# A change to a kernel

A Trainium2 kernel in raw Bass. Each change is traced through the code before it is run; then its result is given, and at the end why.

## The kernel

This version passes the check below.

~~~python
import concourse.bass as bass
from concourse import mybir
from contextlib import ExitStack
F32 = mybir.dt.float32
BF16 = mybir.dt.bfloat16
F16 = mybir.dt.float16
ALU = mybir.AluOpType
ACT = mybir.ActivationFunctionType
def lstm_then_gru_residual(nc, x, cond, Wx, Wh, b, W_z, U_z, C_z, b_z, W_r, U_r, C_r, b_r, W, U, C, b_h, out):
    N, T, D = x.shape
    P = 128
    assert D == P and Wx.shape[1] == 4 * P and T % 4 == 0 and 4 * N == P
    NG = 4
    L = NG * N
    TG = P // N
    Q = T // TG
    NP = T // 2
    LAG = 3
    FILL = 320
    FILL_C = 384
    BUSY = 4
    x_groups = x.rearrange("b (q t) d -> q t b d", t=TG)
    out_groups = out.rearrange("b (q t) d -> q t b d", t=TG)
    ctx = ExitStack()
    with ctx:
        def sb(name, shape, dt=F32):
            return ctx.enter_context(nc.sbuf_tensor(name, shape, dt))
        def bank(name):
            return ctx.enter_context(nc.psum_tensor(name, [P, 512], F32))
        def sem(name):
            return ctx.enter_context(nc.semaphore(name))
        ident = sb("ident", [P, P])
        x_rows = sb("x_rows", [P, Q, D])
        cond_rows = sb("cond_rows", [N, D])
        X2 = sb("X2", [P, T * N])
        condT = sb("condT", [P, N])
        x_half = sb("x_half", [P, P])
        x_first = sb("x_first", [P, P])
        Wx_raw = sb("Wx_raw", [P, NG * P])
        Wh_raw = sb("Wh_raw", [P, NG * P])
        Wx_s = sb("Wx_s", [P, NG * P])
        condT_half = sb("condT_half", [P, N])
        Wh_part = sb("Wh_part", [P, 3, NG * P], BF16)
        Wh_left = sb("Wh_left", [P, 1, NG * P])
        gW_raw = sb("gW_raw", [P, 3, P])
        gU_raw = sb("gU_raw", [P, 3, P])
        gC = sb("gC", [P, 3, P])
        gW = sb("gW", [P, 3, P])
        gU = sb("gU", [P, 3, P])
        gb = sb("gb", [P, 3])
        V_rh = sb("V_rh", [P, 2, 2, N])
        V_z = sb("V_z", [P, 2, N])
        b_cols = sb("b_cols", [P, NG])
        b_wide = sb("b_wide", [P, TG, NG, N])
        gates = sb("gates", [P, 2, 5 * N])
        vu = sb("vu", [P, 2, 2 * N])
        th = sb("th", [P, 2, N])
        H = sb("H", [P, 4 * N])
        H_part = sb("H_part", [P, 2, 2, N], F16)
        X1 = sb("X1", [P, 4 * N])
        G = sb("G", [P, 8 * N])
        tr = sb("tr", [P, 2, N])
        tz = sb("tz", [P, 2, N])
        hh = sb("hh", [P, 2, N])
        RH = sb("RH", [P, 2, N])
        An = sb("An", [P, 2, N])
        Pz = sb("Pz", [P, 2, N])
        y_rows = sb("y_rows", [P, D])
        warm = sb("warm", [P, 1])
        busy = sb("busy", [P, 1], BF16)
        lstm_ps = [bank("lstm_ps0"), bank("lstm_ps1")]
        rh_ps = [bank("rh_ps0"), bank("rh_ps1")]
        z_ps = [bank("z_ps0"), bank("z_ps1")]
        xT_ps = [rh_ps[0], z_ps[0], z_ps[1]]
        idle_ps = bank("idle_ps")
        XT_GROUPS = [(0, 1), (1, 4), (4, 8)]
        y_ps = bank("y_ps")
        cond_ps = y_ps
        x0_in = sem("x0_in")
        x_in = sem("x_in")
        cond_in = sem("cond_in")
        wx_in = sem("wx_in")
        wh_in = sem("wh_in")
        b_in = sem("b_in")
        gw_in = sem("gw_in")
        gu_in = sem("gu_in")
        gc_in = sem("gc_in")
        gb_in = sem("gb_in")
        ident_zero = sem("ident_zero")
        ident_ready = sem("ident_ready")
        opened = sem("opened")
        x_first_ready = sem("x_first_ready")
        first_seeded = sem("first_seeded")
        xT_ready = sem("xT_ready")
        condT_ps_ready = sem("condT_ps_ready")
        x2_ready = sem("x2_ready")
        condT_ready = sem("condT_ready")
        wx_ready = sem("wx_ready")
        wh_step = sem("wh_step")
        wh_left_ready = sem("wh_left_ready")
        wh_ready = sem("wh_ready")
        b_ready = sem("b_ready")
        gw_ready = sem("gw_ready")
        gu_ready = sem("gu_ready")
        v_ps_ready = sem("v_ps_ready")
        v_ready = sem("v_ready")
        lstm_seeded = sem("lstm_seeded")
        gru_seeded = sem("gru_seeded")
        warm_zero = sem("warm_zero")
        busy_zero = sem("busy_zero")
        c_ready = sem("c_ready")
        h_hi_ready = sem("h_hi_ready")
        h_ready = sem("h_ready")
        h_lo_ready = sem("h_lo_ready")
        g_ready = sem("g_ready")
        lstm_pre = sem("lstm_pre")
        gates_ready = sem("gates_ready")
        vu_ready = sem("vu_ready")
        th_ready = sem("th_ready")
        r_pre = sem("r_pre")
        z_pre = sem("z_pre")
        r_ready = sem("r_ready")
        z_ready = sem("z_ready")
        rh_ready = sem("rh_ready")
        hh_pre = sem("hh_pre")
        hh_ready = sem("hh_ready")
        pz_ready = sem("pz_ready")
        x1_ready = sem("x1_ready")
        x1_used = sem("x1_used")
        yx_done = sem("yx_done")
        yT_ready = sem("yT_ready")
        y_rows_ready = sem("y_rows_ready")
        out_done = sem("out_done")
        block = ctx.enter_context(nc.Block())
        def gate_cols(k, g):
            return lstm_ps[k % 2][:, :].rearrange("p (t w) -> p t w", t=TG)[:, :, g * N:(g + 1) * N]
        def r_cols(g):
            return rh_ps[g // 2 % 2][:, g % 2 * 2 * N:g % 2 * 2 * N + N]
        def hh_cols(g):
            return rh_ps[g // 2 % 2][:, g % 2 * 2 * N + N:g % 2 * 2 * N + 2 * N]
        def z_cols(g):
            return z_ps[g // 2 % 2][:, g % 2 * N:g % 2 * N + N]
        def b_over_group(g):
            return b_cols[:, g:g + 1].rearrange("p (a b) -> p a b", a=1).to_broadcast([P, TG, N])
        def gate_scale(g):
            return 0.5 if g < 3 else 1.0
        def run_slots(slot):
            for t in range(T + LAG):
                slot(t)
        @block.sync
        def _(sp):
            sp.dma_start(x_rows[:, 0, :], x_groups[0]).then_inc(x0_in, 16)
            sp.dma_start(Wx_raw[:, :], Wx).then_inc(wx_in, 16)
            sp.dma_start(Wh_raw[:, :], Wh).then_inc(wh_in, 16)
            for j in range(TG):
                sp.dma_start(x_rows[j * N:(j + 1) * N, 1:Q, :],
                             x.rearrange("b (q t) d -> t b q d", t=TG)[j, :, 1:Q, :]).then_inc(x_in, 16)
            for j, w in enumerate((C_r, C_z, C)):
                sp.dma_start(gC[:, j, :], w).then_inc(gc_in, 16)
            for j, w in enumerate((b_r, b_z, b_h)):
                sp.dma_start(gb[:, j:j + 1], w.rearrange("(d a) -> d a", a=1)).then_inc(gb_in, 16)
            for j, w in enumerate((W_r, W_z, W)):
                sp.dma_start(gW_raw[:, j, :], w).then_inc(gw_in, 16)
            with sp.Fori(0, Q) as q:
                sp.wait_ge(y_rows_ready, q + 1)
                sp.dma_start(out_groups[bass.ds(q, 1)], y_rows[:, :]).then_inc(out_done, 16)
            sp.wait_ge(out_done, 16 * Q)
        @block.gpsimd
        def _(pool):
            nc.gpsimd.memset(ident[:, :], 0.0).then_inc(ident_zero, 1)
            pool.wait_ge(ident_zero, 1)
            nc.gpsimd.affine_select(out=ident[:, :], in_=ident[:, :], compare_op=ALU.not_equal, fill=1.0,
                                    base=0, pattern=[[-1, P]], channel_multiplier=1).then_inc(ident_ready, 1)
            for j, w in enumerate((U_r, U_z, U)):
                pool.dma_start(gU_raw[:, j, :], w).then_inc(gu_in, 16)
            pool.wait_ge(b_in, 16)
            for g in range(NG):
                nc.gpsimd.tensor_scalar(b_wide[:, :, g, :], b_over_group(g), gate_scale(g), None,
                                        ALU.mult).then_inc(b_ready, 1)
            pool.wait_ge(wh_step, 4)
            nc.gpsimd.tensor_tensor(Wh_part[:, 2, 2 * P:], Wh_left[:, 0, 2 * P:], Wh_part[:, 1, 2 * P:],
                                    ALU.subtract).then_inc(wh_ready, 1)
            def slot(t):
                if t % 2 == 0 and 2 <= t <= T:
                    p = t // 2 - 1
                    pool.wait_ge(h_ready, 2 * p + 2)
                    if p in (0, 2, 8):
                        pool.wait_ge(x2_ready, 1 + (p > 0) + (p > 2))
                    if p >= 2:
                        pool.wait_ge(x1_used, p - 1)
                        pool.wait_ge(yx_done, p // 2)
                    c = 2 * p % 4 * N
                    nc.gpsimd.tensor_tensor(X1[:, c:c + 2 * N], X2[:, p * 2 * N:(p + 1) * 2 * N],
                                            H[:, c:c + 2 * N], ALU.add).then_inc(x1_ready, 1)
            run_slots(slot)
        @block.scalar
        def _(act):
            act.dma_start(b_cols[:, :], b.rearrange("(g d) -> d g", g=NG),
                          allow_slow_non_contiguous=True).then_inc(b_in, 16)
            act.dma_start(cond_rows[:, :], cond).then_inc(cond_in, 16)
            act.wait_ge(warm_zero, 1)
            nc.scalar.activation(warm[:, :], warm[:, :], ACT.Tanh)
            def seed_lstm(k):
                nc.scalar.copy(lstm_ps[k % 2][:, :], b_wide[:, :, :, :].rearrange("p t g n -> p (t g n)")
                               ).then_inc(lstm_seeded, 1)
            def seed_gru(p):
                nc.scalar.copy(rh_ps[p % 2][:, 0:4 * N], V_rh[:, :, :, :].rearrange("p t g n -> p (t g n)")
                               ).then_inc(gru_seeded, 1)
                nc.scalar.copy(z_ps[p % 2][:, 0:2 * N], V_z[:, :, :].rearrange("p t n -> p (t n)")
                               ).then_inc(gru_seeded, 1)
            act.wait_ge(xT_ready, 1)
            nc.scalar.mul(x_half[:, :], xT_ps[0][:, 0:P], 0.5).then_inc(x_first_ready, 1)
            nc.scalar.copy(x_first[:, :], xT_ps[0][:, 0:P]).then_inc(x_first_ready, 1)
            act.wait_ge(condT_ps_ready, 1)
            nc.scalar.mul(condT_half[:, :], cond_ps[:, 0:N], 0.5).then_inc(condT_ready, 1)
            nc.scalar.copy(condT[:, :], cond_ps[:, 0:N]).then_inc(condT_ready, 1)
            def x2_copy(i):
                a, e = XT_GROUPS[i]
                act.wait_ge(xT_ready, i + 1)
                nc.scalar.mul(X2[:, a * P:e * P], xT_ps[i][:, 0:(e - a) * P], 2.0).then_inc(x2_ready, 1)
            act.wait_ge(wh_left_ready, 1)
            nc.scalar.copy(Wh_part[:, 1, 0:3 * P], Wh_left[:, 0, 0:3 * P]).then_inc(wh_step, 1)
            act.wait_ge(wh_left_ready, 2)
            nc.scalar.copy(Wh_part[:, 1, 3 * P:], Wh_left[:, 0, 3 * P:]).then_inc(wh_step, 1)
            def slot(t):
                g = t - LAG
                if t < T:
                    act.wait_ge(lstm_pre, t + 1)
                    nc.scalar.activation(gates[:, t % 2, 0:L], lstm_ps[t // TG % 2][:, t % TG * L:(t % TG + 1) * L],
                                         ACT.Tanh).then_inc(gates_ready, 1)
                if g >= 0:
                    act.wait_ge(r_pre, g + 1)
                    nc.scalar.activation(tr[:, g % 2, :], r_cols(g), ACT.Tanh).then_inc(r_ready, 1)
                if t < T:
                    act.wait_ge(c_ready, t + 2)
                    nc.scalar.activation(th[:, t % 2, :], gates[:, (t + 1) % 2, L:L + N], ACT.Tanh,
                                         scale=0.5).then_inc(th_ready, 1)
                if g >= 0:
                    act.wait_ge(z_pre, g + 1)
                    nc.scalar.activation(tz[:, g % 2, :], z_cols(g), ACT.Tanh).then_inc(z_ready, 1)
                    act.wait_ge(hh_pre, g + 1)
                    nc.scalar.activation(hh[:, g % 2, :], hh_cols(g), ACT.Tanh).then_inc(hh_ready, 1)
                if t == 0:
                    x2_copy(0)
                if t < 2:
                    x2_copy(t + 1)
                if t == 0:
                    act.wait_ge(b_ready, NG)
                    act.wait_ge(opened, 2)
                    seed_lstm(1)
                if t == 1:
                    act.wait_ge(v_ready, 3)
                    act.wait_ge(opened, 5)
                    seed_gru(0)
                if t == 2:
                    act.wait_ge(opened, 6)
                if t % 2 == 0 and 2 <= t < T:
                    if t >= 4:
                        act.wait_ge(hh_ready, t - 2)
                    seed_gru(t // 2)
                if t % TG == TG - 1 and t // TG + 2 < Q:
                    act.wait_ge(gates_ready, t + 1)
                    seed_lstm(t // TG + 2)
            run_slots(slot)
        @block.vector
        def _(dve):
            nc.vector.memset(busy[:, :], 0.0).then_inc(busy_zero, 1)
            nc.vector.memset(warm[:, :], 0.0).then_inc(warm_zero, 1)
            nc.vector.memset(gates[:, 0, L:L + N], 0.0).then_inc(c_ready, 1)
            nc.vector.memset(G[:, 7 * N:8 * N], 0.0).then_inc(g_ready, 1)
            def lstm_weights(dst, raw, arrived, ready):
                dve.wait_ge(arrived, 16)
                nc.vector.tensor_scalar(dst[:, 0:3 * P], raw[:, 0:3 * P], 0.25, None, ALU.mult).then_inc(ready, 1)
                nc.vector.tensor_scalar(dst[:, 3 * P:], raw[:, 3 * P:], 0.5, None, ALU.mult).then_inc(ready, 1)
            dve.wait_ge(b_in, 16)
            dve.wait_ge(opened, 1)
            for g in range(NG):
                nc.vector.tensor_scalar(gate_cols(0, g).rearrange("p t n -> p t n"), b_over_group(g), gate_scale(g), None,
                                        ALU.mult).then_inc(first_seeded, 1)
            lstm_weights(Wx_s, Wx_raw, wx_in, wx_ready)
            dve.wait_ge(c_ready, 1)
            dve.wait_ge(wh_in, 16)
            for c, e, f in ((0, 3 * P, 0.25), (3 * P, 4 * P, 0.5)):
                nc.vector.tensor_scalar(Wh_part[:, 0, c:e], Wh_raw[:, c:e], f, None, ALU.mult).then_inc(wh_step, 1)
            for j, (c, e, f) in enumerate(((0, 3 * P, 0.25), (3 * P, 4 * P, 0.5))):
                dve.wait_ge(wh_step, j + 1)
                nc.vector.scalar_tensor_tensor(out=Wh_left[:, 0, c:e], in0=Wh_raw[:, c:e], scalar=f,
                                               in1=Wh_part[:, 0, c:e], op0=ALU.mult,
                                               op1=ALU.subtract).then_inc(wh_left_ready, 1)
            def v_setup():
                dve.wait_ge(gb_in, 48)
                dve.wait_ge(v_ps_ready, 1)
                for g, dst in enumerate((V_rh[:, :, 0, :], V_z[:, :, :], V_rh[:, :, 1, :])):
                    nc.vector.tensor_scalar(dst, cond_ps[:, 128 + g * N:128 + (g + 1) * N]
                                            .rearrange("p (a n) -> p a n", a=1).to_broadcast([P, 2, N]),
                                            gb[:, g:g + 1], 0.5 if g < 2 else 1.0,
                                            ALU.add, ALU.mult).then_inc(v_ready, 1)
            def stt(out_, in0, scalar, in1, op0, op1):
                return nc.vector.scalar_tensor_tensor(out=out_, in0=in0, scalar=scalar, in1=in1, op0=op0, op1=op1)
            def slot(t):
                g = t - LAG
                b_, gb_ = t % 2, g % 2
                hc, gc, gp = t % 4 * N, g % 8 * N, (g - 1) % 8 * N
                if t < T:
                    dve.wait_ge(gates_ready, t + 1)
                    stt(vu[:, b_, :], gates[:, b_, 0:2 * N], 1.0, gates[:, b_, 3 * N:5 * N],
                        ALU.add, ALU.mult).then_inc(vu_ready, 1)
                if t < T:
                    dve.wait_ge(vu_ready, t + 1)
                    stt(gates[:, 1 - b_, L:L + N], vu[:, b_, N:2 * N], 0.5, vu[:, b_, 0:N],
                        ALU.mult, ALU.add).then_inc(c_ready, 1)
                if g >= 0:
                    dve.wait_ge(r_ready, g + 1)
                    stt(RH[:, gb_, :], tr[:, gb_, :], 1.0, G[:, gp:gp + N], ALU.add, ALU.mult).then_inc(rh_ready, 1)
                if t == 0:
                    dve.wait_ge(wh_step, 4)
                    nc.vector.tensor_tensor(Wh_part[:, 2, 0:2 * P], Wh_left[:, 0, 0:2 * P], Wh_part[:, 1, 0:2 * P],
                                            ALU.subtract).then_inc(wh_ready, 1)
                if t < T:
                    dve.wait_ge(th_ready, t + 1)
                    stt(H_part[:, b_, 0, :], gates[:, b_, 2 * N:3 * N], 1.0, th[:, b_, :],
                        ALU.add, ALU.mult).then_inc(h_hi_ready, 1)
                    stt(H[:, hc:hc + N], gates[:, b_, 2 * N:3 * N], 1.0, th[:, b_, :],
                        ALU.add, ALU.mult).then_inc(h_ready, 1)
                if g >= 0:
                    dve.wait_ge(z_ready, g + 1)
                    stt(An[:, gb_, :], tz[:, gb_, :], -1.0, G[:, gp:gp + N], ALU.add, ALU.mult)
                if t < T - 1:
                    dve.wait_ge(h_ready, t + 1)
                    nc.vector.tensor_tensor(H_part[:, b_, 1, :], H[:, hc:hc + N], H_part[:, b_, 0, :],
                                            ALU.subtract).then_inc(h_lo_ready, 1)
                if g >= 0:
                    dve.wait_ge(hh_ready, g + 1)
                    stt(Pz[:, gb_, :], tz[:, gb_, :], 1.0, hh[:, gb_, :], ALU.add, ALU.mult).then_inc(pz_ready, 1)
                if g >= 0:
                    dve.wait_ge(pz_ready, g + 1)
                    stt(G[:, gc:gc + N], An[:, gb_, :], -0.5, Pz[:, gb_, :], ALU.mult, ALU.add).then_inc(g_ready, 1)
                if t == 0:
                    v_setup()
                if t == 1:
                    dve.wait_ge(gw_in, 48)
                    nc.vector.tensor_scalar(gW[:, 0:2, :], gW_raw[:, 0:2, :], 0.25, None, ALU.mult).then_inc(gw_ready, 1)
                    nc.vector.tensor_scalar(gW[:, 2, :], gW_raw[:, 2, :], 0.5, None, ALU.mult).then_inc(gw_ready, 1)
                    dve.wait_ge(gu_in, 48)
                    nc.vector.tensor_scalar(gU[:, :, :], gU_raw[:, :, :], 0.25, None, ALU.mult).then_inc(gu_ready, 1)
                if t % TG == 3 and t >= 7:
                    y_out(t // TG - 1)
            def y_out(q):
                dve.wait_ge(yT_ready, q + 1)
                if q >= 1:
                    dve.wait_ge(out_done, 16 * q)
                nc.vector.tensor_scalar(y_rows[:, :], y_ps[:, 0:P], 0.5, None, ALU.mult).then_inc(y_rows_ready, 1)
            run_slots(slot)
            y_out(Q - 1)
        @block.tensor
        def _(pe):
            def mm(out_, lhsT, rhs):
                return nc.tensor.matmul(out_, lhsT, rhs, start=False, stop=False, skip_group_check=True)
            def x_transpose(i):
                a, e = XT_GROUPS[i]
                pe.wait_ge(x0_in if i == 0 else x_in, 16 if i == 0 else 16 * TG)
                for q in range(a, e):
                    last = nc.tensor.transpose(xT_ps[i][:, (q - a) * P:(q - a + 1) * P], x_rows[:, q, :], ident[:, :])
                last.then_inc(xT_ready, 1)
            def lstm_x(k, g):
                mm(gate_cols(k, g), Wx_s[:, g * P:(g + 1) * P], X2[:, k * P:(k + 1) * P])
            def gru_x(p, j):
                a = 2 * p % 4 * N
                if j == 1:
                    dst = z_ps[p % 2][:, 0:2 * N]
                else:
                    dst = rh_ps[p % 2][:, 0:4 * N].rearrange("p (t w) -> p t w", t=2)[:, :, j // 2 * N:(j // 2 + 1) * N]
                return mm(dst, gW[:, j, :], X1[:, a:a + 2 * N])
            def zeros(bank_, cols=512):
                return nc.tensor.matmul(bank_[:, 0:cols], busy[:, :].to_broadcast([P, P]), busy[:, :].to_broadcast([P, cols]),
                                        start=True, stop=True, skip_group_check=True)
            def keep_busy(n, cols=512):
                for _ in range(n):
                    zeros(idle_ps, cols)
            def open_bank(bank_):
                zeros(bank_).then_inc(opened, 1)
            pe.wait_ge(busy_zero, 1)
            open_bank(lstm_ps[0])
            open_bank(lstm_ps[1])
            keep_busy(BUSY)
            pe.wait_ge(ident_ready, 1)
            x_transpose(0)
            keep_busy(2)
            pe.wait_ge(cond_in, 16)
            nc.tensor.transpose(cond_ps[:, 0:N], cond_rows[:, :], ident[0:N, 0:N]).then_inc(condT_ps_ready, 1)
            pe.wait_ge(first_seeded, NG)
            pe.wait_ge(wx_in, 16)
            pe.wait_ge(x_first_ready, 2)
            for g in range(NG):
                mm(gate_cols(0, g), Wx_raw[:, g * P:(g + 1) * P], x_half[:, :] if g < 3 else x_first[:, :])
            pe.wait_ge(condT_ready, 2)
            pe.wait_ge(wh_in, 16)
            def recurrent(t, g, part, hpart):
                return mm(gate_cols(t // TG, g)[:, t % TG, :], Wh_part[:, part, g * P:(g + 1) * P],
                          H_part[:, (t - 1) % 2, hpart, :])
            def slot(t):
                k, s_ = t // TG, t % TG
                g = t - LAG
                if t == 0:
                    for gate in range(NG):
                        last = mm(gate_cols(0, gate)[:, 0, :], Wh_raw[:, gate * P:(gate + 1) * P],
                                  condT[:, :] if gate == 3 else condT_half[:, :])
                    last.then_inc(lstm_pre, 1)
                elif t < T:
                    if t == 1:
                        pe.wait_ge(wh_step, 4)
                        pe.wait_ge(wh_ready, 2)
                    pe.wait_ge(h_hi_ready, t)
                    for gate in range(NG):
                        for part in range(3):
                            recurrent(t, gate, part, 0)
                    pe.wait_ge(h_lo_ready, t)
                    for gate in range(NG):
                        for part in range(2):
                            last = recurrent(t, gate, part, 1)
                    last.then_inc(lstm_pre, 1)
                if t == 0:
                    x_transpose(1)
                    pe.wait_ge(gc_in, 48)
                    for j in range(3):
                        last = nc.tensor.matmul(cond_ps[:, 128 + j * N:128 + (j + 1) * N], gC[:, j, :], condT[:, :],
                                                start=(j == 0), stop=True, skip_group_check=True)
                    last.then_inc(v_ps_ready, 1)
                if t == 1:
                    x_transpose(2)
                if t == 0:
                    keep_busy(1)
                if t == 1:
                    pe.wait_ge(x2_ready, 2)
                    open_bank(rh_ps[0])
                    open_bank(rh_ps[1])
                    open_bank(z_ps[0])
                if t == 2:
                    pe.wait_ge(x2_ready, 3)
                    open_bank(z_ps[1])
                if t % 2 == 0 and 2 <= t <= T:
                    p = t // 2 - 1
                    if p == 0:
                        pe.wait_ge(gw_ready, 2)
                    pe.wait_ge(gru_seeded, 2 * p + 2)
                    pe.wait_ge(x1_ready, p + 1)
                    gru_x(p, 0)
                if s_ == 1 and t > TG:
                    y_x1(k - 1)
                if s_ == 3:
                    if k + 1 < Q:
                        lstm_x(k + 1, 2)
                    elif t < T:
                        keep_busy(1)
                if g >= 0:
                    gp = (g - 1) % 8 * N
                    if g == 0:
                        pe.wait_ge(gu_ready, 1)
                    pe.wait_ge(g_ready, g + 1)
                    mm(r_cols(g), gU[:, 0, :], G[:, gp:gp + N]).then_inc(r_pre, 1)
                    mm(z_cols(g), gU[:, 1, :], G[:, gp:gp + N]).then_inc(z_pre, 1)
                if t % 2 == 0 and 2 <= t <= T:
                    gru_x(p, 1)
                    gru_x(p, 2).then_inc(x1_used, 1)
                if s_ == 1 and k + 1 < Q:
                    if k == 0:
                        pe.wait_ge(wx_ready, 2)
                        pe.wait_ge(x2_ready, 2)
                    pe.wait_ge(lstm_seeded, k + 1)
                    lstm_x(k + 1, 0)
                    lstm_x(k + 1, 1)
                if s_ == 3:
                    if t >= 7:
                        y_g(k - 1)
                    if k + 1 < Q:
                        lstm_x(k + 1, 3)
                if t >= T or k + 1 == Q and s_ % 2 == 1:
                    keep_busy(1)
                if g >= 0:
                    pe.wait_ge(rh_ready, g + 1)
                    mm(hh_cols(g), gU[:, 2, :], RH[:, g % 2, :]).then_inc(hh_pre, 1)
                if 2 <= t < T - 1:
                    keep_busy(1, FILL)
                if t >= T - 1:
                    keep_busy(2)
            def y_x1(q):
                if q >= 1:
                    pe.wait_ge(y_rows_ready, q)
                nc.tensor.matmul(y_ps[:, 0:P], X1[:, :], ident[:, :], start=True, stop=False,
                                 skip_group_check=True).then_inc(yx_done, 1)
            def y_g(q):
                gc = q % 2 * TG * N
                pe.wait_ge(g_ready, TG * q + TG + 1)
                mm(y_ps[:, 0:P], G[:, gc:gc + TG * N], ident[:, :]).then_inc(yT_ready, 1)
            run_slots(slot)
            y_g(Q - 1)
_INS = ['x', 'cond_1024', 'L0_cond_Wx', 'L0_cond_Wh', 'L0_cond_b',
        'L1_cond_W_z', 'L1_cond_U_z', 'L1_cond_C_z', 'L1_cond_b_z',
        'L1_cond_W_r', 'L1_cond_U_r', 'L1_cond_C_r', 'L1_cond_b_r',
        'L1_cond_W', 'L1_cond_U', 'L1_cond_C', 'L1_cond_b']
def kernel(**inputs):
    import numpy as _np
    import concourse.bacc as _bacc
    from concourse import mybir as _mybir
    from concourse.bass_utils import run_bass_kernel_spmd as _run
    nc = _bacc.Bacc("TRN2", target_bir_lowering=False, num_devices=1)
    arrays, args = {}, []
    for name in _INS:
        a = _np.ascontiguousarray(inputs[name])
        arrays[f"in_{name}_dram"] = a
        args.append(nc.dram_tensor(f"in_{name}_dram", a.shape, _mybir.dt.from_np(a.dtype), kind="ExternalInput").ap())
    args.append(nc.dram_tensor("out_0_dram", inputs["x"].shape, _mybir.dt.float32, kind="ExternalOutput").ap())
    lstm_then_gru_residual(nc, *args)
    r = _run(nc, [arrays], core_ids=[0])
    return r.results[0]["out_0_dram"]
~~~

## The check

Each version is built for the chip and then run in the instruction-level simulator with its race detector on. The run must end, and the outputs must be finite and agree with the reference within bounds. A version can fail by a data race, a semaphore race, a deadlock, NaN or inf, wrong values, a read of memory that it has not written, or a refusal by the build. The simulator fills memory that was never written with NaN and refuses most reads of bytes that still belong to an earlier tile.

## Change 1, to the kernel above

~~~diff
--- before.py
+++ after.py
@@ -47,6 +47,7 @@
         gC = sb("gC", [P, 3, P])
         gW = sb("gW", [P, 3, P])
         gU = sb("gU", [P, 3, P])
+        gU_half = sb("gU_half", [P, P])
         gb = sb("gb", [P, 3])
         V_rh = sb("V_rh", [P, 2, 2, N])
         V_z = sb("V_z", [P, 2, N])
@@ -124,6 +125,7 @@
         rh_ready = sem("rh_ready")
         hh_pre = sem("hh_pre")
         hh_ready = sem("hh_ready")
+        an_ready = sem("an_ready")
         pz_ready = sem("pz_ready")
         x1_ready = sem("x1_ready")
         x1_used = sem("x1_used")
@@ -310,6 +312,8 @@
                     stt(gates[:, 1 - b_, L:L + N], vu[:, b_, N:2 * N], 0.5, vu[:, b_, 0:N],
                         ALU.mult, ALU.add).then_inc(c_ready, 1)
                 if g >= 0:
+                    if t >= T:
+                        dve.wait_ge(g_ready, g + 1)
                     dve.wait_ge(r_ready, g + 1)
                     stt(RH[:, gb_, :], tr[:, gb_, :], 1.0, G[:, gp:gp + N], ALU.add, ALU.mult).then_inc(rh_ready, 1)
                 if t == 0:
@@ -324,7 +328,7 @@
                         ALU.add, ALU.mult).then_inc(h_ready, 1)
                 if g >= 0:
                     dve.wait_ge(z_ready, g + 1)
-                    stt(An[:, gb_, :], tz[:, gb_, :], -1.0, G[:, gp:gp + N], ALU.add, ALU.mult)
+                    stt(An[:, gb_, :], tz[:, gb_, :], -1.0, G[:, gp:gp + N], ALU.add, ALU.mult).then_inc(an_ready, 1)
                 if t < T - 1:
                     dve.wait_ge(h_ready, t + 1)
                     nc.vector.tensor_tensor(H_part[:, b_, 1, :], H[:, hc:hc + N], H_part[:, b_, 0, :],
@@ -343,6 +347,7 @@
                     nc.vector.tensor_scalar(gW[:, 2, :], gW_raw[:, 2, :], 0.5, None, ALU.mult).then_inc(gw_ready, 1)
                     dve.wait_ge(gu_in, 48)
                     nc.vector.tensor_scalar(gU[:, :, :], gU_raw[:, :, :], 0.25, None, ALU.mult).then_inc(gu_ready, 1)
+                    nc.vector.tensor_scalar(gU_half[:, :], gU_raw[:, 0, :], -0.125, None, ALU.mult).then_inc(gu_ready, 1)
                 if t % TG == 3 and t >= 7:
                     y_out(t // TG - 1)
             def y_out(q):
@@ -455,9 +460,13 @@
                 if g >= 0:
                     gp = (g - 1) % 8 * N
                     if g == 0:
-                        pe.wait_ge(gu_ready, 1)
+                        pe.wait_ge(gu_ready, 2)
+                    if t >= T:
+                        pe.wait_ge(pz_ready, g)
+                        mm(r_cols(g), gU[:, 0, :], Pz[:, (g - 1) % 2, :]).then_inc(r_pre, 1)
                     pe.wait_ge(g_ready, g + 1)
-                    mm(r_cols(g), gU[:, 0, :], G[:, gp:gp + N]).then_inc(r_pre, 1)
+                    if t < T:
+                        mm(r_cols(g), gU[:, 0, :], G[:, gp:gp + N]).then_inc(r_pre, 1)
                     mm(z_cols(g), gU[:, 1, :], G[:, gp:gp + N]).then_inc(z_pre, 1)
                 if t % 2 == 0 and 2 <= t <= T:
                     gru_x(p, 1)
@@ -481,7 +490,13 @@
                     mm(hh_cols(g), gU[:, 2, :], RH[:, g % 2, :]).then_inc(hh_pre, 1)
                 if 2 <= t < T - 1:
                     keep_busy(1, FILL)
-                if t >= T - 1:
+                if T - 1 <= t < T + LAG - 1:
+                    keep_busy(1)
+                    pe.wait_ge(an_ready, g + 1)
+                    if g % 2 == 0:
+                        pe.wait_ge(hh_ready, g + 1)
+                    mm(r_cols(g + 1), gU_half[:, :], An[:, g % 2, :])
+                if t == T + LAG - 1:
                     keep_busy(2)
             def y_x1(q):
                 if q >= 1:
~~~

### Trace

1. The hunks in order:
- `gU_half`, a new SBUF [P, P] fp32 tensor, 512 bytes per partition.
- `an_ready`, a new semaphore.
- DVE, `t >= T`: a new wait on `g_ready` before RH.
- DVE: the An instruction now increments `an_ready`.
- DVE, slot 1: a new write of `gU_half` from `gU_raw[:, 0, :]`, with a second increment of `gu_ready`.
- PE: the `gu_ready` wait goes from 1 to 2. For `t >= T` the r matmul reads Pz under `pz_ready`, ahead of the `g_ready` wait.
- PE, end of slot: for slots T-1 to T+LAG-2, one `keep_busy`, waits on `an_ready` and sometimes `hh_ready`, and a matmul of `gU_half` by An into `r_cols(g + 1)`. The last slot keeps `keep_busy(2)`.

2. Sizes. `4 * N == P` gives N=32 and TG=4. `XT_GROUPS` ends at 8, so Q=8 and T=32. Slots run 0 to 34 and g = t-3. The tail `t >= T` is slots 32, 33, 34 with g = 29, 30, 31. The An matmul runs in slots 31, 32, 33 with g = 28, 29, 30, and feeds r for g = 29, 30, 31. Every r that lost its G matmul gets exactly one Pz and one An matmul.

3. Algebra. `stt(G[:, gc:gc + N], An..., -0.5, Pz..., ALU.mult, ALU.add)` makes G = -0.5·An + Pz. The former r term was 0.25·U_r applied to G. The new terms are `gU[:, 0, :]` (0.25·U_r) on Pz and -0.125·U_r on An. Since 0.25 × -0.5 = -0.125, the sum is the same. `gU_raw[:, 0, :]` holds U_r because the pool loads `(U_r, U_z, U)`.

4. New operands. `gU_half` is written by DVE after `dve.wait_ge(gu_in, 48)`, before its first use in slot 31. PE waits `gu_ready` at 2 in slot 3, and only the two slot-1 instructions increment that semaphore, so 2 means both have finished. The matmuls take fp32 SBUF operands [128, 128] and [128, 32] and write 32 fp32 columns of one PSUM bank. That is legal; 512 bytes of growth is negligible.

5. Is the right half of Pz read, after it was written? Pz(g) goes to `Pz[:, g % 2, :]` and raises `pz_ready` to g+1. Slot 32: `pe.wait_ge(pz_ready, 29)` means Pz(28) is done, and index (29-1)%2 = 0 is Pz(28). Slot 33: 30 means Pz(29), index 1. Slot 34: 31 means Pz(30), index 0. These match.

6. Is the right half of An read? `an_ready` rises to g+1 with An(g). Slot 31 waits for 29, and An(28) is in half 0, g%2 = 0. Slots 32 and 33 wait for 30 and 31 and read halves 1 and 0. No other instruction increments `an_ready`.

7. Can DVE overwrite An or Pz while PE reads? An(30) overwrites half 0 in DVE slot 33, after `z_ready` 31. That comes from `z_pre` 31, raised by a PE matmul in slot 33, behind the slot-31 An matmul. The Trainium skill's TensorE page says that matmuls start and complete in program order, so the read has ended. An(31) closes against the slot-32 read by `z_ready` 32. Pz(30) needs `hh_ready` 31, thus `hh_pre` 31, behind the slot-32 Pz read. Pz(31) likewise follows the slot-33 read.

8. Bank occupancy for the An matmul. Slot 31: `r_cols(29)` is `rh_ps[0]`, columns 2N to 3N. ACT may still be reading `hh_cols(28)` in the same bank. Here g=28 is even, so PE waits `hh_ready` 29 first. `r_ready` for 28 lies behind that in ACT's chain: hh(28) needs the hh matmul, which needed RH(28).
Slot 32: `r_cols(30)` is `rh_ps[1]`, and g=29 is odd, so there is no hh wait. Does ACT touch `rh_ps[1]` then? Its last reader was hh(27), and seed_gru(15) in ACT slot 30 wrote it. PE passed `pe.wait_ge(gru_seeded, 32)` earlier in slot 32, and that seed waited for `hh_ready` 28. ACT's slot-32 reads for g=29 are in `rh_ps[0]`. No conflict.
Slot 33: `r_cols(31)` is `rh_ps[1]`, shared with hh(30); g=30 is even and the wait is `hh_ready` 31.

9. Bank occupancy for the Pz matmul, now ahead of the `g_ready` wait. Slot 32 writes `rh_ps[0]`: `pz_ready` 29 implies hh(28) was read. Slot 33 writes `rh_ps[1]` with no ACT reader until `r_pre` 31. Slot 34 writes `rh_ps[1]` after `pz_ready` 31, which implies hh(30) ended. The z matmul stays behind `g_ready`.

10. Do the accumulators hold what they should? `r_cols(29)` got seed_gru(14) and `gru_x(14, 0)` in slot 30 before the slot-31 An add. `r_cols(30)` and `r_cols(31)` got seed 15 and `gru_x(15, 0)` at the start of slot 32, before the An matmuls in slots 32 and 33. The banks were opened earlier with `start=True` over all 512 columns, so the bits are set and non-start matmuls add. The `r_pre` increment sits on the Pz matmul, later than the An matmul on PE, so ACT sees both terms.

11. What did the old r matmul's G wait order by transitivity? RH on DVE reads G(g-1), and `r_ready` no longer implies it. The PSUM chain is replaced by `dve.wait_ge(g_ready, g + 1)`: one memset plus G(0..g-1) gives g+1, so 30 in slot 32 is exactly G(28). An's G read follows on that queue. The tr halves: tr(29) overwrites what RH(27) read, and PE waited `rh_ready` 28 in slot 30. For tr(30) and tr(31), the `rh_ready` waits of slots 31 and 32 do the same. RH(29) follows `r_pre` 30, behind the hh matmul that read RH(27).

12. Can the new waits stall for ever? Slot 31: PE has already issued lstm_pre 32, r, z and `hh_pre` 29 when it waits for `an_ready` 29 and `hh_ready` 29. Those need ACT and DVE slot 31 only. DVE's `y_out(6)` sits after Pz and G, and its yT comes from `y_g(6)`, already issued. Slots 32 and 33: `r_pre` needs Pz of the previous slot, then DVE's own earlier G, then RH, then `hh_pre`; An needs `z_pre`, issued before it. Slot 33's `y_x1(7)` waits `y_rows_ready` 7, given by DVE at slot 31's end. No cycle appears.

13. The remaining `keep_busy` cut touches only `idle_ps`, which nobody reads.

14. The riskiest new access is the slot-31 and slot-33 An matmul into a bank where ACT still reads hh; `pe.wait_ge(hh_ready, g + 1)` closes it for even g, and odd g changes bank. The early RH read of G is closed by the new `g_ready` wait. No fault was found, so a pass is forecast.

Verdict before the run: it passes the check (chance of passing: 93 in 100).

### Result

The version passed the check.

## Why change 1 passed

A near version failed with a data race:

~~~text
RaceCondition: Single-core race (core 0)
READ(G) without proper synchronization with prior op WRITE(G) which is DVE instruction #303, but this READ is only synchronized with DVE instructions through #302.
Prior Instruction I-1140 : DVE TensorScalarPtr wait:S[pz_ready]>=29 out=[dt.float32@G_set+128:[[256, 128], [1, 32]]] in=[dt.float32@An_set:[[64, 128], [1, 32]], -0.5, dt.float32@Pz_set:[[64, 128], [1, 32]]] op0=AluOpType.mult reverse0=False op1=AluOpType.add reverse1=False apply_transpose=False is_tensor_scalar_addr=False is_scalar_tensor_tensor=True is_tensor_tensor_scan=False negate_second_output=False  update:S[g_ready]++1
[cut]
~~~

From that version to this one:

~~~diff
--- before.py
+++ after.py
@@ -313,4 +313,6 @@
                         ALU.mult, ALU.add).then_inc(c_ready, 1)
                 if g >= 0:
+                    if t >= T:
+                        dve.wait_ge(g_ready, g + 1)
                     dve.wait_ge(r_ready, g + 1)
                     stt(RH[:, gb_, :], tr[:, gb_, :], 1.0, G[:, gp:gp + N], ALU.add, ALU.mult).then_inc(rh_ready, 1)
~~~

The place most open to a fault is the RH instruction on DVE in the tail. In slots with `t >= T` it still reads `G[:, gp:gp + N]`, but r is now built from Pz and An, so `r_pre` no longer comes after PE's `pe.wait_ge(g_ready, g + 1)`. Before the change that PE wait, then `r_pre` and `r_ready`, told DVE that G was written. The line that restores the order is `dve.wait_ge(g_ready, g + 1)`: in slot 32 it asks for 30, one memset plus G(0) to G(28).

The near version lacks exactly that line. Its message names the write of G under `pz_ready` at 29, which is G(28) at `G_set+128` (28 % 8 * 32 = 128), and a read ordered only through the instruction before it. The reader is cut off; it is likely RH(29), the first instruction of slot 32 that reads G(28).

The deciding rule is that program order on DVE does not make a read after a write safe. The message enforces it, and the Trainium skill's VectorE page states it: the DRAIN between operations is no such fence, and a semaphore is one of its remedies. The near version's behaviour on a chip is not run.

The trace in hindsight. The forecast was right. Step 11 decided it: "`r_ready` no longer implies it", with 30 in slot 32 being exactly G(28); the near version's message confirms that this wait is needed. Step 2 infers T=32 from `XT_GROUPS`, as the shapes are not printed; the message's 29 fits, since the first tail slot then follows G(28). The pass settles, for the simulator, the stall doubt of step 12. The check's list does not name bank collisions; the bank arguments of steps 8 and 9 are drawn from the code.

To carry over. When a change makes an engine's input ready without passing through an older semaphore wait, list every later read that relied on that wait, same-engine reads on DVE included, and check that a wait or an explicit drain still covers each.
